# A change to a kernel

A Trainium2 kernel in raw Bass. Each change is traced through the code before it is run; then its result is given, and at the end why.

## The inputs

From the reference program:

~~~python
kernel_name = 'mk_decoder_postln_d1_seqx_r4_1db7b8'
~~~

The reference program's inputs, by name, type and shape:

~~~text
x: float32 [8, 512, 256]
ctx_1024: float32 [8, 512, 256]
L0_attn_Wq: float32 [256, 256]
L0_attn_Wkv: float32 [256, 512]
L0_attn_q_g: float32 [16]
L0_attn_q_b: float32 [16]
L0_attn_k_g: float32 [16]
L0_attn_k_b: float32 [16]
L0_attn_Wwin: float32 [256, 32]
L0_attn_bwin: float32 [32]
L0_attn_Wout: float32 [256, 256]
L0_ffn_router_w: float32 [8, 256]
L0_ffn_expert_w1: float32 [8, 1024, 256]
L0_ffn_expert_w2: float32 [8, 256, 1024]
~~~

## The kernel

This version passes the check below. Parts that the changes do not touch are left out, as marked.

~~~python
from contextlib import ExitStack
import concourse.bass as bass
from concourse import mybir
F32 = mybir.dt.float32
I32 = mybir.dt.int32
U32 = mybir.dt.uint32
BF16 = mybir.dt.bfloat16
F16 = mybir.dt.float16
ALU = mybir.AluOpType
ACT = mybir.ActivationFunctionType
AX = mybir.AxisListType
P = 128
B, L, E = 8, 512, 256
T = B * L
C = E // P
H, D = 16, 16
K = 17
R = K // 2
CHUNK = T // P
ROWS = CHUNK + 2 * R
GROUPS = 4
GROUP = CHUNK // GROUPS
# ... lines 23 to 28 stand in the diff
SCALE = D ** -0.5
PENALTY = 1e4
W0 = (K + 1) // 2
LANES = D + 1
QK = K * H * LANES
ORDER = tuple(range(CHUNK - GROUP, CHUNK)) + tuple(range(CHUNK - GROUP))
X_QUAD = 4
K_PIECE = 2
K_PIECES = GROUP // K_PIECE
QT = L // P
TILES = T // P
GROUPS3 = TILES // QT
MASKED = 1e10
LOW = 10824
N_EXP, TOP, F = 8, 2, 1024
FB = F // P
EW = C * F
HALF = EW // 2
# ... lines 47 to 97 left out
def decoder_layer(nc, x, x_steps, ctx, ctx_t, Wq, Wkv, q_g, q_b, k_g, k_b, Wwin, bwin, Wout,
                  router_t, w1_t, w2_t, shape_consts, out):
    stack = ExitStack()
    with stack:
        def sb(name, shape, dt=F32):
            return stack.enter_context(nc.sbuf_tensor(name, shape, dt))
        def sem(name):
            return stack.enter_context(nc.semaphore(name))
# ... lines 106 to 109 left out
        arena = sb("arena", [P, LOW + (CHUNK + 2 * ROWS) * E])
# ... lines 111 to 123 left out
        def next_low(phase, *shape):
            start = low_used.get(phase, 0)
            n = 1
            for m in shape:
                n *= m
            low_used[phase] = start + n
            assert start + n <= LOW, (phase, start + n)
            return carve(low, start, *shape)
# ... lines 132 to 134 left out
        ones_pp = ones_col[:, :].to_broadcast([P, P])
# ... lines 136 to 212 left out
        bias3 = next_low("end", GROUPS3, QT)
        q_all = carve(big, 0, CHUNK, E)
        k_all = carve(big, CHUNK * E, ROWS, E)
        v_all = carve(big, (CHUNK + ROWS) * E, ROWS, E)
        qk_prod = carve(mid, 0, K, H, LANES)
        av_prod = [carve(mid, QK, W0, E), carve(mid, QK + W0 * E, K - W0, E)]
        av_last = [carve(mid, 0, W0, E), carve(mid, W0 * E, K - W0, E)]
        x_step = carve(mid, 0, 2, X_QUAD, C, P)
        act_qk = carve(mid, QK, 2, 2 * E)
        cen_qk = carve(mid, QK + 4 * E, 2, 2 * E)
        sq_qk = carve(mid, QK + 8 * E, 2, 2 * E)
        head_r = carve(mid, QK + 12 * E, GROUP, 2 * H)
        gate = next_low("window", CHUNK, H, R + 1)
        gains = next_low("window", 2, D)
        win_bias = next_low("window", 2 * H)
# ... lines 228 to 234 stand in the diff
        mean1 = next_low("window", CHUNK)
        rstd1 = next_low("window", CHUNK)
        score = next_low("window", 2, K * H)
        prob = next_low("window", 2, K * H)
        peak = next_low("window", 2, H)
        total = next_low("window", 2, H)
        inv_total = next_low("window", 2, H)
        win = carve(low, low_used["window"], CHUNK, 2 * H)
        w_piece = next_low("window", 2, PIECE)
        w_squares = next_low("window", 2, PIECES)
        w_sum = next_low("window", 2)
        w_in = carve(low, low_used["window"], C, QKVW)
        mixed_t = next_low("window", 2, C, P)
        tanh_y = next_low("window", 2, E)
        x_res = next_low("window", 2, E)
        y_sb = next_low("window", 2, E)
        psum = stack.enter_context(nc.psum_tensor("psum", [P, 8, 512], F32))
        q_psum = psum[:, 2:4, 0:E]
        raw = psum[:, 6, 0:K * H]
        last_inv = psum[:, 6, K * H:K * H + H]
        squares_beside = psum[:, 7, 0:E]
# ... lines 256 to 262 stand in the diff
        win_sig = psum[:, 7, 0:CHUNK // 2 * 2 * H].rearrange("p (n x) -> p n x", x=2 * H)
        count_psum = psum[:, 4, 0:P]
        count_and_gap = sem("count_and_gap")
        weights_loaded = sem("weights_loaded")
        fills_made = sem("fills_made")
        halo_zeroed = sem("halo_zeroed")
        w_in_loaded = sem("w_in_loaded")
        gains_loaded = sem("gains_loaded")
        x_first_loaded = sem("x_first_loaded")
# ... lines 272 to 278 stand in the diff
        centred = sem("centred")
        squared = sem("squared")
        var_done = sem("var_done")
        halo_loaded = sem("halo_loaded")
        sig_done = sem("sig_done")
        gained = sem("gained")
        var_eps = sem("var_eps")
        root_done = sem("root_done")
        gate_done = sem("gate_done")
        rstd_heads = sem("rstd_heads")
        q_scaled = sem("q_scaled")
        newton_step = sem("newton_step")
        k_scaled = sem("k_scaled")
        k_ready = sem("k_ready")
        q_ready = sem("q_ready")
        width_done = sem("width_done")
        gate_arg = sem("gate_arg")
# ... lines 296 to 356 left out
        w_piece_loaded = sem("w_piece_loaded")
# ... lines 358 to 404 left out
        def _(sp):
# ... lines 406 to 428 left out
            sp.dma_start(router_w[:, :, :], router_t.rearrange("(c p) n -> p c n", p=P)).then_inc(weights_loaded, 16)
            for m in range(2, 6):
                load_x_steps(m)
            def load_halos(kv):
                for left in (True, False):
                    if kv is k_all:
                        sp.wait_ge(k_ready, K_PIECES * (1 if left else 2))
                    for b in range(B):
                        a, z = b * PER, (b + 1) * PER
                        if left:
                            sp.dma_start(kv[a + 1:z, 0:R, :], kv[a:z - 1, CHUNK:CHUNK + R, :]).then_inc(halo_loaded, 16)
                        else:
                            sp.dma_start(kv[a:z - 1, R + CHUNK:ROWS, :], kv[a + 1:z, R:2 * R, :]).then_inc(halo_loaded, 16)
            sp.wait_ge(halo_zeroed, 4)
            sp.wait_ge(silu_done, 2 * GROUP)
            load_halos(v_all)
# ... lines 445 to 451 stand in the diff
                for k, w in enumerate((w1_t, w2_t)):
                    parts = w.rearrange("e r c -> (e r c)").rearrange("(n p x) -> n p x", p=P, x=PIECE)
                    sp.dma_start(w_piece[:, k, :], parts[bass.ds(t, 1)].rearrange("a p x -> p (a x)")).then_inc(w_piece_loaded, 16)
                if past(t, 2):
                    sp.wait_ge(res_summed, t - 1)
                sp.dma_start(x_res[:, u, :], x_chunk[:, bass.ds(t, 1), :].rearrange("p a e -> p (a e)")).then_inc(x_res_loaded[u], 16)
            steps(sp, CHUNK, load_x_res)
            for a, z in PARTS:
                sp.wait_ge(x1_ready, min(z, CHUNK - LAG))
                if z > CHUNK - LAG:
                    sp.wait_ge(x1_last, z - (CHUNK - LAG))
                sp.dma_start(x1_chunk[:, a:z, :], q_all[:, a:z, :]).then_inc(x1_stored, 16)
            def load_sequence(b, u, i):
                if past(b, 2):
                    sp.wait_ge(sum2_done, QT * (b - 1))
# ... lines 467 to 506 left out
        def _(pe):
# ... lines 508 to 544 left out
            def turn_last_sum():
                pe.wait_ge(mixed_copied, CHUNK - 2)
                pe.wait_ge(last_av_ready, 2 + LAST_SUMS)
                for c in range(C):
                    last = nc.tensor.matmul(psum[:, 1, c * P:(c + 1) * P], av_last[0][:, 0, c * P:(c + 1) * P], ident,
                                            start=(c == 0), stop=(c == C - 1), skip_group_check=True)
                last.then_inc(av_used, 2)
            def project_out(t, u):
                pe.wait_ge(mixed_copied, t + 1)
                if past(t, 2):
                    pe.wait_ge(y_parts, t - 1)
                    pe.wait_ge(res_kept, t - 1)
                for c in range(C):
                    last = nc.tensor.matmul(psum[:, 4 + u, 0:E], mixed_t[:, u, c, :], w_out[:, c, :],
                                            start=(c == 0), stop=(c == C - 1))
                last.then_inc(y_done, 1)
# ... lines 561 to 569 stand in the diff
                nc.tensor.matmul(res_psum[:, u, :], ident, x_res[:, u, :], start=True, stop=False, skip_group_check=True)
                nc.tensor.matmul(res_psum[:, u, :], ident, tanh_y[:, u, :], start=False, stop=True,
                                 skip_group_check=True).then_inc(res_summed, 1)
            steps(pe, CHUNK - 2, mix, 4)
            sum_window(CHUNK - 2, 0, 0)
            add_x(CHUNK - 3, 1, CHUNK // 2 - 2)
            sum_window(CHUNK - 2, 0, 1)
            turn_last_sum()
            project_out(CHUNK - 2, 0)
            project_out(CHUNK - 1, 1)
            add_x(CHUNK - 2, 0, CHUNK // 2 - 1)
            add_x(CHUNK - 1, 1, CHUNK // 2 - 1)
            pe.wait_ge(y_parts, CHUNK)
            pe.wait_ge(w_summed, 1)
            nc.tensor.matmul(psum[:, 0, 0:2], ones_pp, w_sum[:, :], start=True, stop=True).then_inc(w_total, 1)
            def transpose_x1(u, c):
# ... lines 586 to 745 left out
        def _(act):
# ... lines 747 to 751 left out
            def silu(n, u):
                act.wait_ge(qkv_done, n + 1)
                if n >= 2:
                    act.wait_ge(centred, n - 1)
                nc.scalar.activation(act_qk[:, u, :], psum[:, u, :], ACT.Silu)
                nc.scalar.activation(v_all[:, ORDER[n] + R, :], psum[:, 2 + u, 0:E], ACT.Silu)
                nc.scalar.activation(win[:, n, :], psum[:, 2 + u, E:E + 2 * H], ACT.Copy).then_inc(silu_done, 1)
            def head_roots(j):
                act.wait_ge(var_eps, j + 1)
                nc.scalar.activation(head_root[j], head_var[j], ACT.Sqrt).then_inc(root_done, 1)
            def half_of(k):
                return slice(k * CHUNK // 2, (k + 1) * CHUNK // 2)
            def win_silus(k):
                act.wait_ge(win_biased, k + 1)
                nc.scalar.activation(win[:, half_of(k), :], win[:, half_of(k), :], ACT.Silu).then_inc(win_silu, 1)
# ... lines 767 to 774 stand in the diff
                if n:
                    square(n - 1, (n - 1) % 2)
                if n % GROUP == 1 and n > GROUP:
                    head_roots(n // GROUP - 1)
                if n == 2 * GROUP + 2:
# ... lines 780 to 785 stand in the diff
                    act.wait_ge(y_done, t - 1)
                nc.scalar.activation(mixed_t[:, u], psum[:, u:u + 1, 0:C * P].rearrange("p a (c n) -> p (a c) n", n=P),
                                     ACT.Copy).then_inc(mixed_copied, 1)
            def parts_of_y(t, u):
                act.wait_ge(y_done, t + 1)
                if past(t, 2):
                    act.wait_ge(res_summed, t - 1)
                nc.scalar.activation(tanh_y[:, u, :], psum[:, 4 + u, 0:E], ACT.Tanh, scale=0.5).then_inc(tanh_done, 1)
                nc.scalar.activation(y_sb[:, u, :], psum[:, 4 + u, 0:E], ACT.Copy)
                act.wait_ge(tanh_done, t + 1)
                nc.scalar.activation(tanh_y[:, u, :], tanh_y[:, u, :], ACT.Copy, scale=0.5, bias=0.5).then_inc(y_parts, 1)
            def mixed_out(t, u):
                copy_mixed(t, u)
                parts_of_y(t, u)
            def copy_queries(t, u):
                if past(t, 2):
# ... lines 802 to 804 left out
                nc.scalar.activation(q_psum[:, u:u + 1, :], row(q_all, t), ACT.Copy).then_inc(q_beside, 1)
            def lay_penalties(t, gate_at):
                if past(t, 1):
                    act.wait_ge(qk_summed, t)
                gates = row(gate, t + gate_at).rearrange("p a h r -> p r (a h)")
                lane = qk_prod[:, :, :, D]
                nc.scalar.activation(lane[:, R:, :], gates, ACT.Copy, scale=-PENALTY / SCALE).then_inc(penalties_laid, 1)
                nc.scalar.activation(lane[:, R - 1::-1, :], gates[:, 1:, :], ACT.Copy,
                                     scale=-PENALTY / SCALE).then_inc(penalties_laid, 1)
            def window(t, u, i, gate_at, more=True):
                act.wait_ge(score_ready, t + 1)
                nc.scalar.activation(score[:, u, :], score[:, u, :], ACT.Exp, scale=SCALE).then_inc(exp_done, 1)
# ... lines 817 to 836 left out
            def keep(t, u):
                act.wait_ge(res_summed, t + 1)
                nc.scalar.activation(row(q_all, t), res_psum[:, u:u + 1, :], ACT.Copy,
                                     accum_out=res_sum[:, bass.ds(t, 1)]).then_inc(res_kept, 1)
            def take_mean(t):
                act.wait_ge(res_kept, t + 1)
                nc.scalar.activation(neg_mean[:, bass.ds(t, 1)], res_sum[:, bass.ds(t, 1)], ACT.Copy,
                                     scale=-1.0 / E).then_inc(res_mean_made, 1)
            def take_spread(t):
                act.wait_ge(res_mean_made, t + 1)
                if past(t, 1):
                    act.wait_ge(res_squared, t)
                nc.scalar.activation(squares_beside, q_all[:, bass.ds(t, 1), :].rearrange("p a e -> p (a e)"), ACT.Square,
                                     bias=neg_mean[:, bass.ds(t, 1)],
                                     accum_out=res_spread[:, bass.ds(t, 1)]).then_inc(res_squared, 1)
            def norm1(t):
                if not isinstance(t, int) or t % GROUP == 0:
                    act.wait_ge(norm1_shift, t // GROUP + 1)
                nc.scalar.activation(row(q_all, t), row(q_all, t), ACT.Identity, bias=mean1[:, bass.ds(t, 1)],
                                     scale=rstd1[:, bass.ds(t, 1)]).then_inc(x1_ready, 1)
            act.wait_ge(silu_done, CHUNK)
            act.wait_ge(q_ready, 2 * order_of_group(0) + 2)
            for t in range(2):
                copy_queries(t, t)
            square(CHUNK - 1, 1)
            win_silus(1)
# ... lines 863 to 870 stand in the diff
            steps(act, LAG, lambda t, u, i: window(t, u, i, GROUP), LAG)
            steps(act, turn - 2, lambda t, u, i: window(t, u, i, GROUP), LAG, LAG)
            window(turn - 2, 0, turn // 2 - 1, GROUP)
            window(turn - 1, 1, turn // 2 - 1, GROUP - CHUNK)
            steps(act, CHUNK - 2, lambda t, u, i: window(t, u, i, GROUP - CHUNK), turn, turn)
            for t in range(CHUNK - 2, CHUNK):
                window(t, t % 2, t // 2, GROUP - CHUNK, more=False)
            take_mean(CHUNK - 4)
            take_spread(CHUNK - 4)
            keep(CHUNK - 3, 1)
            take_mean(CHUNK - 3)
            take_spread(CHUNK - 3)
            copy_mixed(CHUNK - 2, 0)
            copy_mixed(CHUNK - 1, 1)
            parts_of_y(CHUNK - 2, 0)
            parts_of_y(CHUNK - 1, 1)
# ... lines 887 to 890 left out
            def copy_x1t(b):
                for c in range(C):
# ... lines 893 to 895 left out
                    nc.scalar.activation(x1_t[:, c, :], psum[:, 4 + c, :], ACT.Copy).then_inc(tok_copied, 1)
            def attend(b, u, i, more=True):
                if past(b, 1):
                    high_parts(b - 1, 0)
                def exp(t):
# ... lines 901 to 905 left out
                    nc.scalar.activation(probs[:, t % 2, 0:(t + 1) * P], psum[:, t, 0:(t + 1) * P], ACT.Exp,
                                         bias=bias2[:, u, t:t + 1], scale=1.0 / E ** 0.5,
                                         accum_out=row_sum[:, u, t:t + 1]).then_inc(exp2_done, 1)
                def copy(t):
# ... lines 910 to 916 left out
                    nc.scalar.activation(probs_t[:, t % 2, 0:t + 1, :], psum[:, 4 + t % 2, 0:(t + 1) * P].rearrange(
                        "p (k n) -> p k n", n=P), ACT.Copy).then_inc(pt_copied, 1)
# ... lines 919 to 935 left out
            def high_part(e, k, half):
# ... lines 937 to 940 left out
                part = slice(half * HALF, (half + 1) * HALF)
                nc.scalar.activation(w_high[:, bass.ds(e, 1), k, part], w_f32[:, bass.ds(e, 1), k, part],
                                     ACT.Copy, scale=w_scale[:, k:k + 1]).then_inc(w_high_made, 1)
# ... lines 944 to 946 left out
            def keep_x2(b, u):
                act.wait_ge(normed2, QT * (b + 1))
                nc.scalar.activation(x2[:, bass.ds(QT * b, QT), :], x1_n[:, u], ACT.Copy).then_inc(x2_ready, QT)
            def x2_transposed(b):
                act.wait_ge(x2t_done, b + 1)
                nc.scalar.activation(x2_t[:, :, :], psum[:, 6:8, :], ACT.Copy).then_inc(x2t_copied, 1)
# ... lines 953 to 957 left out
            for t in range(QT):
                act.wait_ge(tile_turned, t + 1)
                nc.scalar.activation(x2_t[:, :, t * P:(t + 1) * P], psum[:, t, 0:C * P].rearrange("p (c n) -> p c n", n=P),
                                     ACT.Copy).then_inc(tile_copied, 1)
# ... lines 962 to 964 left out
            nc.scalar.activation(count_psum, consts[:, AT_COUNT:AT_COUNT + P], ACT.Copy).then_inc(count_and_gap, 1)
# ... lines 966 to 968 left out
            def lot(s, v, i):
                u = v % 2
                act.wait_ge(rows_t_done, s + 1)
                nc.scalar.activation(rows_hi[:, u, :], psum[:, u, 0:E], ACT.Copy, scale=2.0 ** X_BITS).then_inc(rows_high, 1)
# ... lines 973 to 976 left out
            def result_beside(s, v, i):
# ... lines 978 to 982 left out
                nc.scalar.activation(y_side[:, u, :], psum[:, 6 + u, E:2 * E], ACT.Identity,
                                     scale=gate_col[:, v, :]).then_inc(y_beside, 1)
            def gelu(s, u):
# ... lines 986 to 988 left out
                nc.scalar.activation(hid[:, u, :].rearrange("p (h f) -> p h f", h=2), psum[:, 2 + 2 * u:4 + 2 * u, :], ACT.Gelu,
                                     scale=up_scale).then_inc(gelu_done, 1)
            act.wait_ge(routing_products, 2)
            nc.scalar.activation(gates_t[0:TOP * TILES, :], psum[0:TOP * TILES, 3, 0:P], ACT.Copy).then_inc(gates_copied, 1)
            for i in range(TOP * TILES // PART):
                act.wait_ge(slot_tiles, i + 1)
                nc.scalar.activation(is_slot[:, i * PART:(i + 1) * PART, SLOTS:], is_slot[:, i * PART:(i + 1) * PART, SLOTS:],
                                     ACT.Copy, scale=consts[:, AT_ROW:AT_ROW + 1]).then_inc(slots_marked, 1)
# ... lines 997 to 1004 left out
            def norm3(g):
                act.wait_ge(shift3_made, g + 1)
                for t in range(QT if g < GROUPS3 - 1 else QT // 2):
                    nc.scalar.activation(sum3[:, g, t, :], sum3[:, g, t, :], ACT.Identity, bias=bias3[:, g, t:t + 1],
                                         scale=rstd3[:, g, t:t + 1]).then_inc(out_ready, 1)
# ... lines 1010 to 1012 left out
        def _(pool):
            def done(ins, signal, count):
                ins.then_inc(signal, 1)
                pool.wait_ge(signal, count)
            nc.gpsimd.memset(ones_col[:, :], 1.0).then_inc(fills_made, 1)
            nc.gpsimd.memset(v_all[:, 0:R, :], 0.0).then_inc(halo_zeroed, 1)
            nc.gpsimd.memset(v_all[:, R + CHUNK:ROWS, :], 0.0).then_inc(halo_zeroed, 1)
            nc.gpsimd.memset(minus_half[:, :], -0.5).then_inc(fills_made, 1)
            pool.wait_ge(fills_made, 2)
            def gain_qk(n, u):
                pool.wait_ge(centred, n + 1)
                at, apart = ORDER[n] * E, (CHUNK + R) * E
                both = big[:, at:at + 2 * apart].rearrange("p (m x) -> p m x", x=apart)[:, :, 0:E]
                nc.gpsimd.tensor_tensor(both.rearrange("p m (h d) -> p m h d", d=D),
                                        cen_qk[:, u, :].rearrange("p (m h d) -> p m h d", m=2, d=D),
                                        gains.unsqueeze(2).to_broadcast([P, 2, H, D]), ALU.mult).then_inc(gained, 1)
# ... lines 1029 to 1031 left out
            def scale_queries(j, half):
                pool.wait_ge(gained, GROUP * (j + 1))
                pool.wait_ge(rstd_heads, j + 1)
                part = queries_of(j, half).rearrange("p s (h d) -> p s h d", d=D)
                rstd = query_rstd[:, j % 2, half * GROUP // 2:(half + 1) * GROUP // 2, :]
                nc.gpsimd.tensor_tensor(part, part, rstd.unsqueeze(3).to_broadcast([P, GROUP // 2, H, D]),
                                        ALU.mult).then_inc(q_scaled, 1)
            def shift_queries(j, half):
                pool.wait_ge(q_scaled, 2 * j + half + 1)
                part = queries_of(j, half).rearrange("p s (h d) -> p (s h) d", d=D)
                nc.gpsimd.tensor_tensor(part, part, biases[:, 0:1, :].to_broadcast([P, GROUP // 2 * H, D]),
                                        ALU.add).then_inc(q_ready, 1)
            pool.wait_ge(gains_loaded, 16 * 5)
            def finish_queries(n):
                j, at = (n - 4) // GROUP - 1, (n - 4) % GROUP
                if j >= 0 and at % 4 == 0:
# ... lines 1048 to 1056 stand in the diff
                                             score[:, u, :].rearrange("p (h w) -> p h w", w=K),
                                             inv_total[:, u, :].unsqueeze(2).to_broadcast([P, H, K]), ALU.mult), prob_made, t + 1)
                for half, (a, n) in enumerate(((0, W0), (W0, K - W0))):
                    if past(t, 1):
                        pool.wait_ge(av_used, 2 * t + half - 1)
                    values = v_all[:, bass.ds(t + a, n), :].rearrange("p w (h d) -> p w h d", d=D)
                    weights = prob[:, u, :].rearrange("p (h w) -> p w h", w=K)[:, a:a + n, :].unsqueeze(3)
                    weights = weights.to_broadcast([P, n, H, D])
                    nc.gpsimd.tensor_tensor(av_prod[half][:, :, :].rearrange("p w (h d) -> p w h d", d=D),
                                            values, weights, ALU.mult).then_inc(av_ready, 1)
            def silu_y(t, u):
                pool.wait_ge(y_parts, t + 1)
                nc.gpsimd.tensor_tensor(tanh_y[:, u, :], tanh_y[:, u, :], y_sb[:, u, :], ALU.mult).then_inc(silu_y_made, 1)
            def window(t, u, i):
                pool.wait_ge(peak_found, t + 1)
                scores = score[:, u, :].rearrange("p (h w) -> p h w", w=K)
                nc.gpsimd.tensor_tensor(scores, scores, peak[:, u, :].unsqueeze(2).to_broadcast([P, H, K]),
                                        ALU.subtract).then_inc(score_ready, 1)
# ... lines 1075 to 1084 left out
            def norm_part(k):
# ... lines 1086 to 1088 left out
                nc.gpsimd.tensor_scalar(rstd, res_spread[:, a:z], 1.0 / E, EPS, ALU.mult, ALU.add).then_inc(norm1_step, 1)
# ... lines 1090 to 1093 left out
            for k in range(3):
                steps(pool, PARTS[k][1] + 4, window, 6, PARTS[k - 1][1] + 4 if k else 0)
                norm_part(k)
            steps(pool, CHUNK, window, 6, PARTS[2][1] + 4)
# ... lines 1098 to 1103 left out
            for i in range(TOP * TILES // PART):
                pool.wait_ge(slot_hits, i + 1)
                pairs = slice(i * PART, (i + 1) * PART)
                nc.gpsimd.tensor_tensor(is_slot[:, pairs, 0:SLOTS], is_slot[:, pairs, SLOTS:],
                                        consts[:, AT_TILE + i * PART:AT_TILE + (i + 1) * PART].unsqueeze(2)
                                        .to_broadcast([P, PART, SLOTS]), ALU.mult).then_inc(slot_tiles, 1)
# ... lines 1110 to 1125 left out
            def send(s, v):
# ... lines 1127 to 1129 left out
                nc.gpsimd.indirect_dma_start(sum_dram, bass.IndirectOffsetOnAxis(slot_dst[:, s:s + 1], 0), y_rows[:, v, :], None,
                                             compute_op=ALU.add).then_inc(y_added, 16)
# ... lines 1132 to 1141 left out
        def _(dve):
            def done(ins, signal, count):
                ins.then_inc(signal, 1)
                dve.wait_ge(signal, count)
            def variance(n, u):
                dve.wait_ge(squared, n + 1).then_inc(dve_waited, 1)
                nc.vector.tensor_reduce(head_var[n // GROUP][:, n % GROUP, :], sq_qk[:, u, :].rearrange("p (x d) -> p x d", d=D),
                                        op=ALU.add, axis=AX.X).then_inc(var_done, 1)
            def centre(n, u):
                dve.wait_ge(silu_done, n + 1)
                heads = act_qk[:, u, :].rearrange("p (x d) -> p x d", d=D)
                done(nc.vector.tensor_reduce(head_sum[:, u, :], heads, op=ALU.add, axis=AX.X), head_mean_summed, n + 1)
                if n >= 2:
                    dve.wait_ge(gained, n - 1)
                nc.vector.scalar_tensor_tensor(cen_qk[:, u, :].rearrange("p (x d) -> p x d", d=D),
                                               head_sum[:, u, :].unsqueeze(2).to_broadcast([P, 2 * H, D]), -1.0 / D, heads,
                                               ALU.mult, ALU.add).then_inc(centred, 1)
            def add_eps(j):
                dve.wait_ge(var_done, (j + 1) * GROUP)
                nc.vector.tensor_scalar(head_var[j], head_var[j], 1.0 / D, EPS, ALU.mult, ALU.add).then_inc(var_eps, 1)
# ... lines 1162 to 1167 left out
            def newton_end(j):
# ... lines 1169 to 1171 left out
                nc.vector.tensor_scalar(var, var, -0.5, 1.5, ALU.mult, ALU.add).then_inc(newton_step, 1)
            def rstd_of_heads(j):
                var = head_var[j]
                dve.wait_ge(newton_step, 4 * j + 4)
                if j >= 2:
                    dve.wait_ge(q_scaled, 2 * j - 2)
                nc.vector.tensor_tensor(query_rstd[:, j % 2], var[:, :, 0:H], head_r[:, :, 0:H], ALU.mult).then_inc(rstd_heads, 1)
                nc.vector.tensor_tensor(key_rstd, var[:, :, H:2 * H], head_r[:, :, H:2 * H], ALU.mult).then_inc(k_scaled, 1)
            def scale_keys(j, piece):
                if piece == 0:
                    dve.wait_ge(k_scaled, j + 1)
                    dve.wait_ge(gained, GROUP * (j + 1))
                n = K_PIECE * piece
                first = R + ORDER[GROUP * j + n]
                keys = k_all[:, first:first + K_PIECE, :].rearrange("p s (h d) -> p s h d", d=D)
                nc.vector.tensor_tensor(keys, keys, key_rstd[:, n:n + K_PIECE, :].unsqueeze(3).to_broadcast([P, K_PIECE, H, D]),
                                        ALU.mult).then_inc(k_ready, 1)
            def add_win_bias(k):
                half = slice(k * CHUNK // 2, (k + 1) * CHUNK // 2)
# ... lines 1191 to 1212 stand in the diff
                pads = k_all[:, rows_at:rows_at + R, :].rearrange("p r (h d) -> p (r h) d", d=D)
                nc.vector.tensor_scalar(pads, biases[:, 1:2, :].to_broadcast([P, R * H, D]), -1.0, None,
                                        ALU.mult).then_inc(halo_zeroed, 1)
            dve.wait_ge(win_bias_beside, 1)
            for n in range(CHUNK):
                centre(n, n % 2)
                if n:
                    variance(n - 1, (n - 1) % 2)
                j, at = n // GROUP - 1, n % GROUP
                if j >= 1 and at == 0:
                    scale_keys(j - 1, K_PIECES - 1)
                if j >= 0:
                    if at == 0:
                        add_eps(j)
                    if at == 2:
                        newton_begin(j)
                    if at == 3:
                        newton_end(j)
                    if at == 4:
                        rstd_of_heads(j)
                    if at >= 5:
# ... lines 1234 to 1244 stand in the diff
                variance(CHUNK - 1, 1)
                add_eps(GROUPS - 1)
            def last_gates():
# ... lines 1248 to 1256 stand in the diff
                if past(t, 2):
                    dve.wait_ge(prob_made, t - 1)
                nc.vector.tensor_reduce(score[:, u, :].rearrange("p (h w) -> p w h", w=K), qk_prod, op=ALU.add,
                                        axis=AX.X).then_inc(qk_summed, 1)
            def window(t, u, i):
                dve.wait_ge(q_beside, t + 1)
                queries = q_psum[:, u:u + 1, :].to_broadcast([P, K, E])
                nc.vector.tensor_tensor(qk_prod[:, :, :, 0:D], queries.rearrange("p w (h d) -> p w h d", d=D),
                                        k_all[:, bass.ds(t, K), :].rearrange("p w (h d) -> p w h d", d=D),
                                        ALU.mult).then_inc(qk_multiplied, 1)
                if isinstance(t, int) and t == 0:
                    last_heads()
                if past(t, 1):
                    sum_up(t - 1, 1 - u)
                if not (isinstance(t, int) and t == 0):
# ... lines 1272 to 1282 left out
            def sum_up(t, u):
                dve.wait_ge(exp_done, t + 1)
                nc.vector.tensor_reduce(total[:, u, :], score[:, u, :].rearrange("p (h w) -> p h w", w=K), op=ALU.add,
# ... lines 1286 to 1292 left out
            for g in range(GROUPS):
                if g == 1:
                    dve.wait_ge(k_ready, K_PIECES * GROUPS)
                steps(dve, (g + 1) * GROUP, window, 8, g * GROUP, 4)
# ... lines 1297 to 1299 left out
            done(nc.vector.tensor_tensor(raw.rearrange("p (h w) -> p h w", w=K), score[:, 1, :].rearrange("p (h w) -> p h w", w=K),
                                         last_inv.unsqueeze(2).to_broadcast([P, H, K]), ALU.mult), last_prob, 2)
            for half, (a, n) in enumerate(((0, W0), (W0, K - W0))):
                values = v_all[:, CHUNK - 1 + a:CHUNK - 1 + a + n, :].rearrange("p w (h d) -> p w h d", d=D)
                weights = raw.rearrange("p (h w) -> p w h", w=K)[:, a:a + n, :].unsqueeze(3).to_broadcast([P, n, H, D])
                nc.vector.tensor_tensor(av_last[half].rearrange("p w (h d) -> p w h d", d=D), values, weights,
                                        ALU.mult).then_inc(last_av_ready, 1)
            def add_rows(into, rows, signal, count):
                done(nc.vector.tensor_tensor(into, into, rows, ALU.add), signal, count)
# ... lines 1309 to 1315 left out
            def norm_rows(part):
                a, z = PARTS[part]
                dve.wait_ge(norm1_shift, part + 1)
                for t in range(max(a, CHUNK - LAG), z):
                    nc.vector.tensor_scalar(q_all[:, t, :], q_all[:, t, :], rstd1[:, t:t + 1], mean1[:, t:t + 1], ALU.mult,
                                            ALU.add).then_inc(x1_last, 1)
# ... lines 1322 to 1324 left out
            nc.vector.tensor_reduce(w_sum[:, :], w_squares[:, :, :], op=ALU.add, axis=AX.X).then_inc(w_summed, 1)
# ... lines 1326 to 1329 left out
            done(nc.vector.tensor_scalar(w_exp, w_exp, F32_BIAS + 2, None, ALU.add), w_exps, 3)
            done(nc.vector.tensor_scalar(w_exp, w_exp, 1, None, ALU.logical_shift_right), w_exps, 4)
            hid_bits = TOP_BITS - (E.bit_length() - 1) // 2
            for col, k, sign, add in ((0, 0, -1, 2 * F32_BIAS + TOP_BITS), (1, 1, -1, 2 * F32_BIAS + TOP_BITS),
                                      (2, 0, 1, -X_BITS - TOP_BITS), (3, 0, -1, 2 * F32_BIAS + hid_bits),
                                      (4, 0, 1, -hid_bits), (5, 1, 1, -TOP_BITS)):
                nc.vector.tensor_scalar(scale_bits[:, col:col + 1], w_exp[:, k:k + 1], sign, add, ALU.mult, ALU.add).then_inc(w_exps, 1)
            dve.wait_ge(w_exps, 10)
            nc.vector.tensor_scalar(scale_bits[:, 0:6], scale_bits[:, 0:6], F32_MANT, None, ALU.logical_shift_left).then_inc(w_scaled, 1)
            def attend(b, u, i, more=True):
                def mask(t):
                    dve.wait_ge(s_done, QT * b + t + 1)
                    diag = psum[:, t, t * P:(t + 1) * P]
                    nc.vector.tensor_tensor(diag, diag, consts[:, AT_MASK:AT_MASK + P], ALU.add).then_inc(masked, 1)
# ... lines 1344 to 1347 left out
                def scale_peaks(half):
                    part = slice(half * QT // 2, (half + 1) * QT // 2)
                    dve.wait_ge(peak_found2, QT * b + part.stop)
                    nc.vector.tensor_scalar(bias2[:, u, part], top_peak[:, u, part], -1.0 / E ** 0.5, None,
# ... lines 1352 to 1369 left out
                for t in range(QT):
                    dve.wait_ge(av_done, QT * b + t + 1)
                    done(nc.vector.reciprocal(inv_row[:, u, t:t + 1], row_sum[:, u, t:t + 1]), inv2_made, QT * b + t + 1)
                    nc.vector.scalar_tensor_tensor(x1_n[:, u, t, :], psum[:, 6 + t % 2, 0:E], inv_row[:, u, t:t + 1],
                                                   x1_n[:, u, t, :], ALU.mult, ALU.add).then_inc(sum2_done, 1)
# ... lines 1375 to 1383 left out
                nc.vector.tensor_scalar(rstd2[:, u, :], rstd2[:, u, :], EPS, None, ALU.add).then_inc(var_made, 1)
# ... lines 1385 to 1391 left out
            def low_part(e, k, half):
# ... lines 1393 to 1395 left out
                part = slice(half * HALF, (half + 1) * HALF)
                nc.vector.scalar_tensor_tensor(w_low[:, bass.ds(e, 1), k, part], w_f32[:, bass.ds(e, 1), k, part], w_scale[:, k:k + 1],
                                               w_high[:, bass.ds(e, 1), k, part], ALU.mult, ALU.subtract).then_inc(w_low_made, 1)
            def norm2(b, u):
                dve.wait_ge(rstd_ready, b + 1)
                for t in range(QT):
                    nc.vector.tensor_scalar(x1_n[:, u, t, :], x1_n[:, u, t, :], mean2[:, u, t:t + 1], rstd2[:, u, t:t + 1],
                                            ALU.subtract, ALU.mult).then_inc(normed2, 1)
# ... lines 1404 to 1427 left out
            nc.vector.tensor_tensor(top_v[:, 1, :], top_v[:, 1, :], top_v[:, 0, :], ALU.subtract).then_inc(gap_and_picks, 1)
            count = consts[:, AT_COUNT:AT_COUNT + P]
            done(nc.vector.tensor_tensor(chosen, top_i.unsqueeze(3).to_broadcast([P, TOP, TILES, N_EXP]),
                                         count[:, 0:N_EXP].unsqueeze(1).unsqueeze(1).to_broadcast([P, TOP, TILES, N_EXP]),
                                         ALU.is_equal), spot_step, 1)
            nc.vector.tensor_tensor(picked, chosen[:, 0].rearrange("p t n -> p n t"), chosen[:, 1].rearrange("p t n -> p n t"),
                                    ALU.add).then_inc(gap_and_picks, 1)
# ... lines 1435 to 1437 left out
            done(nc.vector.tensor_scalar(top_v[:, 0, :], top_v[:, 1, :], 1.0, None, ALU.add), gates_made, 1)
# ... lines 1439 to 1443 left out
            done(nc.vector.tensor_tensor_scan(upto.rearrange(flat), psum[:, 1, 0:TILES * N_EXP], picked.rearrange(flat), 0.0,
                                              ALU.add, ALU.max), scan_step, 2)
            nc.vector.tensor_copy(ends[:, 1:], upto[:, :, TILES - 1]).then_inc(scan_step, 1)
            nc.vector.tensor_tensor(place.rearrange(flat), upto.rearrange(flat), psum[:, 0, 0:TILES * N_EXP],
                                    ALU.add).then_inc(place_made, 1)
            dve.wait_ge(scan_step, 3)
            n_lots = 0
            def lots_done(ins):
                nonlocal n_lots
                n_lots += 1
                done(ins, lots_step, n_lots)
            lots_done(nc.vector.scalar_tensor_tensor(lots_i, ends[:, 1:], float(P - 1), ends[:, 0:N_EXP], ALU.add, ALU.subtract))
            lots_done(nc.vector.tensor_scalar(lots_i, lots_i, P.bit_length() - 1, None, ALU.logical_shift_right))
            lots_done(nc.vector.tensor_copy(lots_n, lots_i))
            lots_done(nc.vector.tensor_tensor_scan(lots_end, lots_n, lots_n, 0.0, ALU.add, ALU.max))
            lots_done(nc.vector.tensor_tensor(lots_n, lots_end, lots_n, ALU.subtract))
            lots_done(nc.vector.scalar_tensor_tensor(lots_n, lots_n, float(P), ends[:, 0:N_EXP], ALU.mult, ALU.subtract))
            dve.wait_ge(place_made, 1)
            done(nc.vector.tensor_tensor(place, place, lots_n.unsqueeze(2).to_broadcast([P, N_EXP, TILES]), ALU.add), place_made, 2)
            by_tile = place.rearrange("p n t -> p t n").unsqueeze(1).to_broadcast([P, TOP, TILES, N_EXP])
            done(nc.vector.tensor_tensor(placed, chosen, by_tile, ALU.mult), spot_step, 2)
            with nc.allow_low_precision(reason="one of the eight is a whole number, the others are zero"):
                found = nc.vector.tensor_reduce(spot_i[:, 0], placed, op=ALU.add, axis=AX.X)
# ... lines 1467 to 1472 left out
            for part in range(0, n_pairs, PART):
                nc.vector.tensor_tensor(is_slot[:, part:part + PART, SLOTS:],
                                        spot_slot[:, part:part + PART].unsqueeze(2).to_broadcast([P, PART, SLOTS]),
                                        count_psum[:, 0:SLOTS].unsqueeze(1).to_broadcast([P, PART, SLOTS]),
                                        ALU.is_equal).then_inc(slot_hits, 1)
            dve.wait_ge(spot_step, 5)
            for part in range(0, n_pairs, PART):
                nc.vector.tensor_tensor(is_row[:, part:part + PART, :],
                                        spot_row[:, part:part + PART].unsqueeze(2).to_broadcast([P, PART, P]),
                                        count_psum.unsqueeze(1).to_broadcast([P, PART, P]), ALU.is_equal).then_inc(rows_marked, 1)
            dve.wait_ge(routing_products, 3)
            n_slot = 0
            def slot_done(ins):
                nonlocal n_slot
                n_slot += 1
                done(ins, slot_step, n_slot)
            slot_done(nc.vector.tensor_copy(slot_f[:, 3, :], psum[:, 2, SLOTS:2 * SLOTS]))
            slot_done(nc.vector.scalar_tensor_tensor(slot_f[:, 1, :], psum[:, 2, 0:SLOTS], float(P), slot_f[:, 3, :],
                                                     ALU.mult, ALU.add))
            slot_done(nc.vector.tensor_scalar(slot_pair, slot_f[:, 1, :], -1.0, None, ALU.add))
            nc.vector.tensor_scalar(slot_src, slot_pair, T - 1, None, ALU.bitwise_and).then_inc(sources_made, 1)
            slot_done(nc.vector.tensor_scalar(slot_f[:, 2, :], slot_f[:, 1, :], 0.0, None, ALU.is_equal))
            nc.vector.tensor_tensor(slot_pair, slot_pair, slot_f[:, 2, :], ALU.add).then_inc(routed, 1)
            dve.wait_ge(sources_made, 1)
            nc.vector.scalar_tensor_tensor(slot_dst, slot_f[:, 2, :], consts[:, AT_ROW:AT_ROW + 1], slot_src, ALU.mult,
                                           ALU.add).then_inc(routed, 1)
            done(nc.vector.tensor_tensor(slot_past, count[:, 0:SLOTS].unsqueeze(2).to_broadcast([P, SLOTS, N_EXP]),
                                         lots_end.unsqueeze(1).to_broadcast([P, SLOTS, N_EXP]), ALU.is_ge), past_made, 1)
            done(nc.vector.tensor_reduce(slot_f[:, 0, :], slot_past, op=ALU.add, axis=AX.X), past_made, 2)
            done(nc.vector.tensor_scalar(slot_f[:, 0, :], slot_f[:, 0, :], float(N_EXP - 1), None, ALU.min), past_made, 3)
            half = SLOTS // 2
            words, word_sum = slot_f[:, 1, 0:half], slot_f[:, 1, half:]
            done(nc.vector.scalar_tensor_tensor(words, slot_f[:, 0, 1::2], float(N_EXP), slot_f[:, 0, 0::2], ALU.mult, ALU.add),
                 past_made, 4)
            done(nc.vector.tensor_copy(word_sum, words), past_made, 5)
            for back in (1, 2, 3):
                done(nc.vector.scalar_tensor_tensor(word_sum[:, back:], words[:, 0:half - back], float(N_EXP ** (2 * back)),
                                                    word_sum[:, back:], ALU.mult, ALU.add), past_made, 5 + back)
# ... lines 1511 to 1513 left out
            def lot(s, v, i):
                u = v % 2
                dve.wait_ge(rows_high, s + 1)
                nc.vector.scalar_tensor_tensor(rows_lo[:, u, :], psum[:, u, 0:E], 2.0 ** X_BITS, rows_hi[:, u, :], ALU.mult,
                                               ALU.subtract).then_inc(rows_low, 1)
# ... lines 1519 to 1522 left out
            def split_hidden(s, u):
# ... lines 1524 to 1527 left out
                nc.vector.scalar_tensor_tensor(hid_lo[:, u, :], hid[:, u, :], hid_scale, hid_hi[:, u, :], ALU.mult,
                                               ALU.subtract).then_inc(hid_low, 1)
            def result_out(s, v, i):
# ... lines 1531 to 1535 left out
                nc.vector.scalar_tensor_tensor(y_rows[:, v, :], psum[:, 6 + v % 2, 0:E], gate_col[:, v, :], y_side[:, v % 2, :],
                                               ALU.mult, ALU.add).then_inc(y_copied, 1)
# ... lines 1538 to 1545 left out
            def finish(g):
# ... lines 1547 to 1555 left out
                nc.vector.tensor_scalar(rstd3[:, g, :], rstd3[:, g, :], EPS, None, ALU.add).then_inc(var_made, 1)
# ... lines 1557 to 1564 left out
            for t in range(QT // 2, QT):
                nc.vector.tensor_scalar(sum3[:, g, t, :], sum3[:, g, t, :], mean3[:, g, t:t + 1], rstd3[:, g, t:t + 1],
                                        ALU.subtract, ALU.mult).then_inc(last_ready, 1)
# ... lines 1568 to 1594 left out
~~~

## The check

Each version is built for the chip and then run in the instruction-level simulator with its race detector on. The run must end, and the outputs must be finite and agree with the reference within bounds. A version can fail by a data race, a semaphore race, a deadlock, NaN or inf, wrong values, a read of memory that it has not written, or a refusal by the build. The simulator fills memory that was never written with NaN and refuses most reads of bytes that still belong to an earlier tile.

## Change 1, to the kernel above

~~~diff
--- before.py
+++ after.py
@@ -23,6 +23,7 @@
 PER = L // CHUNK
 PARTS = ((0, 8), (8, 16), (16, 24), (24, 30), (30, 32))
 LAG = 14
+GATE_PARTS = 3
 LAST_SUMS = 5
 QKVW = 3 * E + 2 * H
 EPS = 1e-5
@@ -228,7 +229,6 @@
         query_rstd = next_low("window", 2, GROUP, H)
         w_out = next_low("window", C, E)
         biases = next_low("window", 2, D)
-        sharp = next_low("window", CHUNK // 2, H)
         res_sum = next_low("window", CHUNK)
         neg_mean = next_low("window", CHUNK)
         res_spread = next_low("window", CHUNK)
@@ -256,7 +256,6 @@
         res_psum = psum[:, 4:6, E:2 * E]
         head_sum = psum[:, 4, 0:4 * H].rearrange("p (u x) -> p u x", u=2)
         bias_beside = psum[:, 4, 4 * H:6 * H]
-        edge = psum[:, 4, 256:256 + CHUNK // 2 * H].rearrange("p (n h) -> p n h", h=H)
         head_var = [psum[:, 6 - j % 2, 0:GROUP * 2 * H].rearrange("p (n x) -> p n x", x=2 * H) for j in range(GROUPS)]
         head_root = [psum[:, 6 - j % 2, 256:256 + GROUP * 2 * H].rearrange("p (n x) -> p n x", x=2 * H) for j in range(GROUPS)]
         key_rstd = psum[:, 6, K * H + H:K * H + H + GROUP * H].rearrange("p (n h) -> p n h", h=H)
@@ -272,7 +271,7 @@
         win_biased = sem("win_biased")
         win_silu = sem("win_silu")
         win_bias_beside = sem("win_bias_beside")
-        gate_arg_made = sem("gate_arg_made")
+        sharp_laid = sem("sharp_laid")
         x_step_loaded = [sem("x_step_loaded0"), sem("x_step_loaded1")]
         qkv_done = sem("qkv_done")
         silu_done = sem("silu_done")
@@ -445,7 +444,7 @@
             for m in range(6, CHUNK // X_QUAD):
                 load_x_steps(m)
             load_halos(k_all)
-            sp.wait_ge(sig_done, 2)
+            sp.wait_ge(gate_arg, 2 * GATE_PARTS)
             def load_x_res(t, u, i):
                 if past(t, 1):
                     sp.wait_ge(w_squared, 2 * t)
@@ -561,9 +560,9 @@
             def mix(t, u, i):
                 for half in range(2):
                     sum_window(t, u, half)
+                project_out(t, u)
                 if past(t, 1):
                     add_x(t - 1, 1 - u, i if u else i - 1)
-                project_out(t, u)
             def add_x(t, u, i):
                 pe.wait_ge(x_res_loaded[u], 16 * i + 16)
                 pe.wait_ge(silu_y_made, t + 1)
@@ -767,8 +766,17 @@
             def win_sigmoids(k):
                 act.wait_ge(win_silu, k + 1)
                 nc.scalar.activation(win_sig, win[:, half_of(k), :], ACT.Sigmoid).then_inc(sig_done, 1)
+            def widths(k):
+                act.wait_ge(sig_done, k + 1)
+                nc.scalar.activation(win[:, half_of(k), H:2 * H], win_sig[:, :, H:2 * H], ACT.Copy, scale=9.5, bias=0.5).then_inc(width_done, 1)
+                nc.scalar.activation(win[:, half_of(k), 0:H], win_sig[:, :, 0:H], ACT.Copy, scale=float(R), bias=0.5).then_inc(width_done, 1)
+            def lay_sharp(k, part):
+                if part == 0:
+                    act.wait_ge(width_done, 3 * k + 2)
+                for r in range(3 * part, 3 * part + 3):
+                    nc.scalar.activation(gate[:, half_of(k), :, r], win[:, half_of(k), H:2 * H], ACT.Copy, scale=float(r)).then_inc(sharp_laid, 1)
             def gates(k):
-                act.wait_ge(gate_arg, k + 1)
+                act.wait_ge(gate_arg, GATE_PARTS * (k + 1))
                 nc.scalar.activation(gate[:, half_of(k)], gate[:, half_of(k)], ACT.Sigmoid).then_inc(gate_done, 1)
             for n in range(CHUNK):
                 silu(n, n % 2)
@@ -780,6 +788,10 @@
                     win_silus(0)
                 if n == 2 * GROUP + 4:
                     win_sigmoids(0)
+                if n == 2 * GROUP + 5:
+                    widths(0)
+                if 2 * GROUP + 6 <= n < 2 * GROUP + 6 + GATE_PARTS:
+                    lay_sharp(0, n - 2 * GROUP - 6)
             def copy_mixed(t, u):
                 act.wait_ge(av_used, 2 * t + 2)
                 if past(t, 2):
@@ -863,8 +875,11 @@
             gates(0)
             win_sigmoids(1)
             head_roots(GROUPS - 1)
+            widths(1)
             act.wait_ge(gate_done, 1)
             lay_penalties(0, GROUP)
+            for part in range(GATE_PARTS):
+                lay_sharp(1, part)
             gates(1)
             act.wait_ge(gate_done, 2)
             turn = CHUNK - GROUP
@@ -1048,9 +1063,27 @@
                     scale_queries(j, at // 4)
                 if j >= 0 and at % 4 == 2:
                     shift_queries(j, at // 4)
+            def widen_edge(k):
+                pool.wait_ge(width_done, 3 * k + 2)
+                edge, sharp = (win[:, k * CHUNK // 2:(k + 1) * CHUNK // 2, a:a + H] for a in (0, H))
+                nc.gpsimd.tensor_tensor(edge, edge, sharp, ALU.mult).then_inc(width_done, 1)
+            def gate_args(k, part):
+                pool.wait_ge(width_done, 3 * k + 3)
+                pool.wait_ge(sharp_laid, (R + 1) * k + 3 * part + 3)
+                edge = win[:, k * CHUNK // 2:(k + 1) * CHUNK // 2, 0:H]
+                args = gate[:, k * CHUNK // 2:(k + 1) * CHUNK // 2, :, 3 * part:3 * part + 3]
+                nc.gpsimd.tensor_tensor(args, args, edge.unsqueeze(3).to_broadcast([P, CHUNK // 2, H, 3]),
+                                        ALU.subtract).then_inc(gate_arg, 1)
             for n in range(CHUNK):
                 gain_qk(n, n % 2)
                 finish_queries(n)
+                if n == 2 * GROUP + 7:
+                    widen_edge(0)
+                if 2 * GROUP + 8 <= n < 2 * GROUP + 8 + GATE_PARTS:
+                    gate_args(0, n - 2 * GROUP - 8)
+            widen_edge(1)
+            for part in range(GATE_PARTS):
+                gate_args(1, part)
             def weigh_values(t, u):
                 pool.wait_ge(inv_ready, t + 1)
                 done(nc.gpsimd.tensor_tensor(prob[:, u, :].rearrange("p (h w) -> p h w", w=K),
@@ -1191,22 +1224,6 @@
                 dve.wait_ge(silu_done, half.stop)
                 nc.vector.tensor_tensor(win[:, half, :], win[:, half, :], bias_beside.unsqueeze(1).to_broadcast(
                     [P, CHUNK // 2, 2 * H]), ALU.add).then_inc(win_biased, 1)
-            def widths(k):
-                dve.wait_ge(sig_done, k + 1)
-                if k:
-                    dve.wait_ge(gate_arg, k)
-                nc.vector.tensor_scalar(sharp, win_sig[:, :, H:2 * H], 9.5, 0.5, ALU.mult, ALU.add).then_inc(width_done, 1)
-                nc.vector.tensor_scalar(edge, win_sig[:, :, 0:H], float(R), 0.5, ALU.mult, ALU.add).then_inc(width_done, 1)
-                dve.wait_ge(width_done, 3 * k + 2)
-                nc.vector.tensor_tensor(edge, edge, sharp, ALU.mult).then_inc(width_done, 1)
-            def gate_args(k, r):
-                if r == 0:
-                    dve.wait_ge(width_done, 3 * k + 3)
-                ins = nc.vector.scalar_tensor_tensor(gate[:, k * CHUNK // 2:(k + 1) * CHUNK // 2, :, r], sharp, float(r), edge,
-                                                     ALU.mult, ALU.subtract)
-                ins.then_inc(gate_arg_made, 1)
-                if r == R:
-                    dve.wait_ge(gate_arg_made, (k + 1) * (R + 1)).then_inc(gate_arg, 1)
             dve.wait_ge(gains_loaded, 16 * 5)
             nc.vector.tensor_copy(bias_beside, win_bias).then_inc(win_bias_beside, 1)
             for rows_at in (0, R + CHUNK):
@@ -1234,11 +1251,6 @@
                         scale_keys(j, at - 5)
                 if n == 2 * GROUP + 1:
                     add_win_bias(0)
-                if n == 2 * GROUP + 6:
-                    widths(0)
-                if 2 * GROUP + 7 <= n <= 2 * GROUP + 9:
-                    for r in range(3):
-                        gate_args(0, 3 * (n - 2 * GROUP - 7) + r)
             scale_keys(GROUPS - 2, K_PIECES - 1)
             add_win_bias(1)
             def last_heads():
@@ -1248,9 +1260,6 @@
                 newton_begin(GROUPS - 1)
                 newton_end(GROUPS - 1)
                 rstd_of_heads(GROUPS - 1)
-                widths(1)
-                for r in range(R + 1):
-                    gate_args(1, r)
             def sum_products(t, u):
                 dve.wait_ge(qk_multiplied, t + 1)
                 dve.wait_ge(penalties_laid, 2 * t + 2)
~~~

### Trace

1. The hunks in order.
- `GATE_PARTS = 3` is added.
- `sharp` (16*16 = 256 floats of phase "window") goes, so later "window" buffers start 1 KiB lower.
- `edge` in PSUM bank 4 goes.
- Semaphore `gate_arg_made` goes and `sharp_laid` comes.
- sp waits `gate_arg >= 6` instead of `sig_done >= 2` before loading `w_piece` and `x_res`.
- PE `mix`: `project_out(t)` now precedes `add_x(t-1)`.
- ACT gains `widths` and `lay_sharp`; `gates` waits for 3 or 6.
- ACT loop and tail calls are added.
- Pool gains `widen_edge` and `gate_args`, with calls.
- DVE loses `widths`, `gate_args` and their calls.

2. Arithmetic. Before: `sharp = 9.5*s + 0.5`, `edge = (8*s' + 0.5) * sharp`, gate argument `r*sharp - edge`. After: `win[.., H:2H]` holds sharp, `win[.., 0:H]` holds the edge and is multiplied by sharp on Pool, `gate[.., r] = r*sharp`, then `args - edge`. The values are the same. With R = 8 the parts cover r = 0..2, 3..5, 6..8, all nine lanes. `half_of(0)` is rows 0..15, `half_of(1)` is 16..31, matching Pool's slices. The formula closes.

3. Operands. The Pool operands `win` and `gate` are in SBUF, so the ban on GpSimd touching PSUM is not met; `edge` left PSUM for exactly that use. `args` is [P,16,16,3] and the edge is broadcast to [P,16,16,3]. ACT reads `win_sig` in PSUM, writes SBUF fp32, and uses Copy with numeric scale and bias, as `parts_of_y` does. Scale 0.0 for r = 0 multiplies a finite sharp. Legal.

4. `width_done` has two incrementing engines: can a wait be met by the wrong ones? Half 0: ACT gives 1, 2; Pool waits 2, gives 3; `gate_args(0, .)` waits 3. ACT's 4 and 5 come from `widths(1)`, placed after `gates(0)`, whose `gate_arg >= 3` needs all three `gate_args(0, .)`, and each of those followed 3. So 4 and 5 cannot satisfy an earlier wait. Half 1: Pool and `lay_sharp(1,0)` wait 5, Pool gives 6. `lay_sharp(0,0)` waits 2, and Pool's 3 is itself behind 2. Closed.

5. `sharp_laid` is ACT only: waits 3, 6, 9 then 12, 15, 18 against nine increments per half. `gate_arg` is Pool only: 3, then 6. Both match.

6. Data order of half 0. ACT at n=18 runs `win_silus(0)`, n=20 `win_sigmoids(0)`, n=21 `widths(0)` after `sig_done >= 1`, which covers both the write of `win_sig` and the read of `win`. At n=22, 23, 24 `lay_sharp` runs behind `width_done >= 2`. Pool at n=23 multiplies only lanes 0:H while ACT reads H:2H: read against read on sharp. Pool at n=24..26 reads the edge (own write, waited at 3) and gate lanes (waited by `sharp_laid`). `gates(0)` waits all of them. No unordered pair.

7. Bank 7. `win_sig` fills 16*32 = 512 floats. Writer and reader are now both ACT. Is `win_sigmoids(1)` ordered behind the reads in `widths(0)`? Between them stands `gates(0)`, whose `gate_arg >= 3` follows `width_done >= 2`. The order is by semaphore. DVE no longer touches the bank in this stage, so the removed DVE wait protected nothing that remains.

8. `win` lives longer: who overwrites it? `w_piece` starts at the same offset. One expert matrix set has 8*256*1024 elements; 32 trips over 128 partitions give 512 each, so `w_piece` takes 1024 floats, equal to `win` (32*32). sp now waits `gate_arg >= 6`; the last `gate_args(1,2)` comes after `sharp_laid >= 18`, so both ACT's and Pool's reads are complete. Pool's third `gate_arg` of each half stands for the earlier two: even if its cores are not in lockstep, the count needs all six completions. `x_res` overlays `w_in`; `gate_arg = 6` implies `width_done = 6`, `silu_done = 32` and `qkv_done = 32`, so PE has finished with `w_in`. Closed.

9. Does the new chain hang during the loop? Pool n=23 waits ACT n=21, whose `silu(21)` needs `centred >= 20`, behind `gained` 18. Pool's `gate_args(0,2)` at n=26 waits ACT n=24, where `silu(24)` needs `centred >= 23`, behind `gained >= 21`. Pool has given 24 and more by then. No cycle.

10. Tail. ACT waits `q_ready >= 2*order_of_group(0)+2`. With rows 0..7 as second group this is 4: Pool's `shift_queries(1,1)` at n=26, inside its loop. `win_silus(1)` needs DVE's `add_win_bias(1)`, which precedes DVE's window steps; `head_roots(3)` needs `add_eps(3)`, which stands in `last_heads` inside DVE's `window(0)`, behind `q_beside >= 1` from ACT's earlier `copy_queries`. Then `widths(1)` frees Pool's `widen_edge(1)`. ACT's `lay_penalties(0)` needs only `gate_done 1`. `lay_sharp(1, .)` waits 5, `gates(1)` waits Pool, which waits only on ACT instructions already behind. DVE may meanwhile stand in `window(0)`: its `last_gates` no longer feeds the gates, while its `last_heads` still gives the `add_eps(3)` that `head_roots(3)`, just ahead of `widths(1)` on ACT, waits for. The gates chain has no cycle. Row t=8 reads gate row 16, half 1, after `gate_done >= 2`.

11. PE reorder, t=29: `sum_window(29)`, `project_out(29)`, `add_x(28)`. `project_out(29)` waits `mixed_copied >= 30`, `y_parts >= 28`, `res_kept >= 28`. The last needs `res_summed 28`, from `add_x(27)` in `mix(28)`: earlier on PE. At t=2, `res_kept >= 1` needs `add_x(0)`, issued in `mix(1)`. Good. The remaining question: does ACT run `keep(t-1)` before `copy_mixed(t)`? `keep(28)` waits `res_summed >= 29`, given by `add_x(28)`, now behind `project_out(29)`, which waits `copy_mixed(29)`. If ACT kept 28 first, that would be a cycle. The deciding body of ACT's `window` is left out. The printed parts show `parts_of_y(t)` waiting only `res_summed >= t-1`, which is `add_x(t-2)`; that wait is compatible with the new order. In the tail, `keep(29)` precedes `copy_mixed(30)`, and there PE still has `add_x(29)` before `project_out(30)`, so the tail closes.

12. Banks under the reorder. `project_out(t,u)` writes bank 4+u and `add_x(t-1,1-u)` writes bank 5-u. Each start flag clears a whole bank's bits, per the Trainium skill's PSUM page; neither group is open when the other begins in its own bank, because both finish their two matmuls consecutively. `add_x(t-1)` enters bank 5-u after `silu_y_made >= t`, which follows `y_parts >= t`, so ACT's reads of y there are done. `project_out(t)` enters bank 4+u after `res_kept >= t-1`. No collision.

13. Shifted buffers only move down by 256 floats, so the `LOW` assertion is eased. Overlays by other phases are left out and cannot be placed.

14. Weighing. No printed line fails. The riskiest new access is the long-lived `win` under `w_piece`, closed by `sp.wait_ge(gate_arg, 2 * GATE_PARTS)`. The residual risk is a hang from the order of `keep` and `copy_mixed` in ACT's unseen window body. The forecast is a pass.

Verdict before the run: it passes the check (chance of passing: 77 in 100).

### Result

The version passed the check. It also gave the right result on a Trainium2 chip.

## Why change 1 passed

A near version failed with a data race:

~~~text
RaceCondition: Single-core race (core 0)
WRITE(arena) without proper synchronization with prior op WRITE(arena) that updates w_piece_loaded to 32, but this WRITE only waited on w_piece_loaded >= 0. The prior op is SDMA packets on HWDGE queue of SP (qSPDynamicHW) engines 0,1,2,3,4,5,6,7,8,9,10,11,12,13,14,15 (#57 on engine 0).
Prior Instruction I-120 :  SP DMACopy out=[dt.float32@arena_set+7328:[[43592, 128], [1, 512]]] in=[dt.float32@w2_t_set:[[512, 128], [1, 512]]] queue=qSPDynamicHW mode=Copy oob_is_err=True cce_op=AluOpType.bypass single_packet=False ant_dge_precooked=True  update:S[w_piece_loaded]+=16
[cut]
~~~

From that version to this one:

~~~diff
--- before.py
+++ after.py
@@ -445,5 +445,5 @@
                 load_x_steps(m)
             load_halos(k_all)
-            sp.wait_ge(sig_done, 2)
+            sp.wait_ge(gate_arg, 2 * GATE_PARTS)
             def load_x_res(t, u, i):
                 if past(t, 1):
~~~

The easiest place to break is the overlay: `win = carve(low, low_used["window"], CHUNK, 2 * H)` and `w_piece`, allocated next, start at the same offset, and both hold 1024 floats. Before the change the widths lived in `sharp` and `edge`, so `win` was dead once `sig_done` reached 2 and that wait was enough. Now ACT's `widths` writes `win` after the sigmoid, Pool's `widen_edge` rewrites it, and `lay_sharp` and `gate_args` read it.

`sp.wait_ge(gate_arg, 2 * GATE_PARTS)` holds the loads until all six `gate_args` are complete. Those follow `sharp_laid` 18 and `width_done` 6, so every access to `win` has ended.

The near version differs only in keeping `sp.wait_ge(sig_done, 2)`. Its message names the `w2_t` load at arena offset 7328, 512 floats, and a later arena write that waited on nothing from `w_piece_loaded`. With `w_piece` at 6816, offset 7328 is row 16 of `win`, the start of half 1. The unnamed write is therefore likely `widths(1)`, or else `widen_edge(1)`. The deciding rule comes from the code's overlay and the message: a DMA into reused bytes must be ordered after the compute engines' last uses of those bytes.

The trace in hindsight. The forecast was right. Step 8 decided it: it saw that `win` lives longer under `w_piece` and closed the overlap with the `gate_arg` wait. Its 512 floats per matrix agree with the message. Step 11 rested on left-out lines, the body of ACT's `window`, for the order of `keep` and `copy_mixed`. The pass settles that no hang arises there. Step 13 left overlays by other phases open; the passing check, which includes the race detector, found no fault in them.

To carry over. When a change keeps an overlaid buffer in use for longer, find what shares its bytes and check that the next occupant's load waits for the new last reader or writer, not for the step that used to be last.
